# A change to a kernel

A Trainium2 kernel in raw Bass. Each change is traced through the code before it is run; then its result is given, and at the end why.

## The inputs

The reference program's inputs, by name, type and shape:

~~~text
x: float32 [3125, 128]
src: int32 [103125]
dst: int32 [103125]
edge_attr_4: float32 [103125, 4]
edge_attr_8: float32 [103125, 8]
edge_type_32: int32 [103125]
edge_weight1: float32 [103125, 1]
node_vec1: float32 [3125, 1]
L0_gnn_w_lin1_s: float32 [32, 32]
L0_gnn_w_lin1_v: float32 [32, 32]
L0_gnn_fc_w1: float32 [8, 64]
L0_gnn_fc_w2: float32 [64, 128]
L0_gnn_w_lin2_s: float32 [64, 32]
L0_gnn_w_lin2_v: float32 [64, 32]
L1_gnn_weight: float32 [8, 128, 128]
L1_gnn_w_comp: float32 [32, 8]
L1_gnn_bias_param: float32 [128]
~~~

## The kernel

This version passes the check below. Parts that the changes do not touch are left out, as marked.

~~~python
import concourse.bass as bass
from concourse import mybir
from contextlib import ExitStack
FP32 = mybir.dt.float32
BF16 = mybir.dt.bfloat16
I32 = mybir.dt.int32
ALU = mybir.AluOpType
ACT = mybir.ActivationFunctionType
AX = mybir.AxisListType
NODES = 3125
FEAT = 128
EDGES = 103125
MUL = 32
HID = 64
BASES = 8
RELS = 32
NB = 125
BLOCKS = NODES // NB
GB = 5
GROUPS = BLOCKS // GB
WIN = 24
HALF = 512
K = HALF // 128
H = 2
TILES = H * K
CHUNK = H * HALF
CHUNKS = -(-EDGES // CHUNK)
TAIL = EDGES - (CHUNKS - 1) * CHUNK
TAIL1 = TAIL - HALF
LAST = CHUNKS - 1
PAIRS = CHUNKS // 2
assert HALF < TAIL < CHUNK and CHUNKS % 2 == 1 and CHUNKS <= 128
WINDOWS = -(-NODES // WIN)
ACC_N = NODES + WIN - 1
COEF = 4
QA = 4
QB = 3
Q = QA + QB
EPS = 1e-5
SILU_NORM = 1.6791767923989418
NUM_NEIGHBORS = 16.0
FC1_SCALE = 8 ** -0.5
LIN2_SCALE = MUL ** -0.5 * SILU_NORM * HID ** -0.5 * NUM_NEIGHBORS ** -0.5 * (2 * MUL) ** -0.5
INV_SQRT3 = 3.0 ** -0.5
PAD_LOW = -1.0
PAD_HIGH = 8192.0
def gnn_two_layers(nc, x, src, dst, ea4, ea8, etype, eweight, lin1_s, lin1_v, fc1, fc2, lin2_s, lin2_v,
                   weight, w_comp, bias, table0, table1, out):
    ctx = ExitStack()
    with ctx:
        def sb(name, shape, dt):
            return ctx.enter_context(nc.sbuf_tensor(name, shape, dt))
        def sem(name):
            return ctx.enter_context(nc.semaphore(name))
        ident = sb("ident", [128, 128], FP32)
# ... lines 56 to 77 left out
        hn = sb("hn", [NB, 2, GB, FEAT], FP32)
        hT = sb("hT", [FEAT, 2, GB, NB], FP32)
        rows_out = sb("rows_out", [NB, 2, GB, FEAT], FP32)
        acc = [sb(f"acc{n}", [FEAT, ACC_N], FP32) for n in range(2)]
        acc_y = sb("acc_y", [FEAT, NODES], FP32)
        src_t = sb("src_t", [128, CHUNKS, TILES], I32)
        rel_t = sb("rel_t", [128, CHUNKS, TILES], FP32)
        ew_t = sb("ew_t", [128, CHUNKS, TILES], FP32)
        et_rows = sb("et_rows", [CHUNKS, CHUNK], BF16)
# ... lines 87 to 95 left out
        general = sb("general", [1, 1], I32)
        ea8_c = sb("ea8_c", [128, 2, H, K * 8], FP32)
        ea4_c = sb("ea4_c", [128, 2, H, K * COEF], FP32)
        idx_c = sb("idx_c", [128, 2, TILES], I32)
        got = sb("got", [128, 2, TILES, FEAT], FP32)
        xT = sb("xT", [TILES * 8, 2, 128], FP32)
        hid = sb("hid", [128, 2, TILES // 2, 128], FP32)
        onehot = sb("onehot", [128, 2, TILES, WIN], FP32)
# ... lines 104 to 110 left out
        src_f = rows[:, 0:1024]
# ... lines 112 to 118 left out
        psum = ctx.enter_context(nc.psum_tensor("psum", [128, 8, 512], FP32))
# ... lines 120 to 130 left out
        cast = sem("cast")
        consts_f = sem("consts_f")
# ... lines 133 to 149 left out
            def __init__(self, n):
                self.stat = sem(f"stat{n}")
                self.aggr = sem(f"aggr{n}")
                self.var = sem(f"var{n}")
                self.root = sem(f"root{n}")
                self.inv = sem(f"inv{n}")
                self.nmr = sem(f"nmr{n}")
                self.normed = sem(f"normed{n}")
                self.stored = [sem(f"stored{n}_0"), sem(f"stored{n}_1")]
        n0, n1 = Norm(0), Norm(1)
        class Pass:
            def __init__(self, n):
                self.idx_ready = sem(f"idx_ready{n}")
                self.gathered = [sem(f"gathered{n}_0"), sem(f"gathered{n}_1")]
                self.onehot = sem(f"onehot{n}")
                self.oc_done = sem(f"oc_done{n}")
                self.agg_done = sem(f"agg_done{n}")
                self.sums_copied = sem(f"sums_copied{n}")
                self.out_done = sem(f"out_done{n}")
                self.acc_done = sem(f"acc_done{n}")
        p0, p1 = Pass(0), Pass(1)
        gather_turn = sem("gather_turn")
# ... lines 172 to 175 left out
        silu_done = sem("silu_done")
        w_done = sem("w_done")
        prod_done = sem("prod_done")
        sel_ready = sem("sel_ready")
        typ_done = sem("typ_done")
        typ1_done = sem("typ1_done")
        cf_done = sem("cf_done")
# ... lines 183 to 190 left out
        N_WEIGHTS = TILES + 2 + 8 + K + 2 + 1
        EARLY_POOL = 5
        AGG0 = 6
        OUT_BANK = 7
        IN_BANKS = ((0, 3), (3, 2))
        def in_bank(bank, n):
            return psum[:, bank, 0:n * 128].rearrange("p (b f) -> p b f", b=n)
        def blocks_of(t, g, n=GB):
            return t.rearrange("(b p) f -> p b f", p=NB)[:, bass.ds(g * GB, n), :]
        def chunks_done(i, r):
            return r * CHUNKS + i + 1
        def slot_uses(slot, m, r):
            return r * (PAIRS + 1 - slot) + m + 1
        def ea_loads(slot, m, r, loads):
            return 16 * (r * (PAIRS + 3 if slot == 0 else PAIRS) + m + loads)
        def pairs_done(m, r):
            return r * (PAIRS + 1) + m + 1
        def pairs(eng, first, body, last):
            first(0, 0, 0)
            first(1, 1, 0)
            with eng.Fori(1, PAIRS) as m:
                for s in range(2):
                    body(m * 2 + s, s, m)
            last(LAST, 0, PAIRS)
        block = ctx.enter_context(nc.Block())
        @block.sync
        def _(sp):
            def load_x(g):
                sp.dma_start(xs[:, g * GB:(g + 1) * GB, :], blocks_of(x, g)).then_inc(x_in[g], 16)
            def load_rows(row, t, arrived):
                full = LAST * CHUNK
                sp.dma_start(row[0:LAST, :], t[0:full].rearrange("(c e) -> c e", e=CHUNK)).then_inc(arrived, 16)
                sp.dma_start(row[LAST:CHUNKS, 0:TAIL], t[full:EDGES].rearrange("(c e) -> c e", c=1)).then_inc(arrived, 16)
# ... lines 224 to 248 left out
            for g in range(K):
                sp.dma_start(wc_bd[RELS * g:RELS * (g + 1), BASES * g:BASES * (g + 1)], w_comp).then_inc(w_in, 16)
            sp.dma_start(w_base[:, 0:4, :], weight[0:4].rearrange("b i o -> i b o")).then_inc(w_in, 16)
            sp.dma_start(w_base[:, 4:8, :], weight[4:8].rearrange("b i o -> i b o")).then_inc(w_in, 16)
            sp.dma_start(bias_c[:, :], bias.rearrange("(f a) -> f a", a=1)).then_inc(w_in, 16)
            for g in range(GROUPS):
                sp.wait_ge(t0_rows, 2 * (g + 1))
                sp.dma_start(blocks_of(table0, g), rows_out[:, g % 2, :, :]).then_inc(n0.stored[g % 2], 16)
            def load(i, s, m, r):
                a8 = ea8[bass.ds(i * CHUNK, CHUNK), :].rearrange("(h p k) c -> p h (k c)", h=H, k=K)
                a4 = ea4[bass.ds(i * CHUNK, CHUNK), :].rearrange("(h p k) c -> p h (k c)", h=H, k=K)
                sp.dma_start(ea8_c[:, s, :, :], a8).then_inc(ea8_in[s], 16)
                sp.dma_start(ea4_c[:, s, :, :], a4).then_inc(ea4_in[s], 16)
            def load_after(i, s, m, r):
                sp.wait_ge(xT_done, chunks_done(i - 2, r))
                sp.wait_ge(p0.oc_done, chunks_done(i - 2, r))
                load(i, s, m, r)
            def load_last(r):
                sp.wait_ge(xT_done, chunks_done(LAST - 2, r))
                sp.wait_ge(p0.oc_done, chunks_done(LAST - 2, r))
                a, b, e = LAST * CHUNK, LAST * CHUNK + HALF, EDGES - EDGES % K
                for t, c, buf, s_in in ((ea8, 8, ea8_c, ea8_in[0]), (ea4, COEF, ea4_c, ea4_in[0])):
                    sp.dma_start(buf[:, 0, 0, :], t[a:b, :].rearrange("(p k) c -> p (k c)", k=K)).then_inc(s_in, 16)
                    sp.dma_start(buf[0:TAIL1 // K, 0, 1, :], t[b:e, :].rearrange("(p k) c -> p (k c)", k=K)).then_inc(s_in, 16)
                    sp.dma_start(buf[TAIL1 // K:TAIL1 // K + 1, 0, 1, 0:(TAIL1 % K) * c],
                                 t[e:EDGES, :].rearrange("(p k) c -> p (k c)", p=1)).then_inc(s_in, 16)
            def load_pass(r):
                load(0, 0, 0, r)
                load(1, 1, 0, r)
                with sp.Fori(1, PAIRS) as m:
                    for s in range(2):
                        load_after(m * 2 + s, s, m, r)
                load_last(r)
            load_pass(0)
            sp.wait_ge(tables, 1)
            many = sp.value_load(general[0:1, 0:1], min_val=0, max_val=1)
            with sp.If(many > 0):
# ... lines 286 to 288 left out
            for g in range(GROUPS):
                sp.wait_ge(n1.normed, (g + 1) * GB)
                sp.dma_start(blocks_of(table1, g), hn[:, g % 2, :, :]).then_inc(n1.stored[g % 2], 16)
            for g in range(GROUPS):
                sp.wait_ge(y_add, 2 * (g + 1))
# ... lines 294 to 297 left out
        def _(pool):
            for n, (row, pad) in enumerate(((src_i, 0), (dst_i, int(PAD_LOW)), (ew_f, 0.0), (et_i, 0))):
                if n:
                    pool.wait_ge(id0, n)
                nc.gpsimd.memset(row[96:CHUNKS, :], pad).then_inc(id0, 1)
            pool.wait_ge(id0, 4)
            nc.gpsimd.memset(lin1[:, :], 0.0).then_inc(zeroed, 1)
            nc.gpsimd.memset(ident[:, :], 0.0).then_inc(zeroed, 1)
            pool.wait_ge(zeroed, 2)
            nc.gpsimd.affine_select(out=ident[:, :], in_=ident[:, :], compare_op=ALU.not_equal, fill=1.0,
                                    base=0, pattern=[[-1, 128]], channel_multiplier=1).then_inc(const, 1)
            pool.wait_ge(src_in, 32)
            nc.gpsimd.tensor_copy(src_f, src_i).then_inc(cast, 1)
            nc.gpsimd.memset(fc1_bd[:, :, :], 0.0).then_inc(zeroed, 1)
            nc.gpsimd.memset(fc2_bd[:, :], 0.0).then_inc(zeroed, 1)
            nc.gpsimd.memset(wc_bd[:, :], 0.0).then_inc(zeroed, 1)
            nc.gpsimd.iota(iota_i[:, :], pattern=[[1, WIN]], base=0, channel_multiplier=0).then_inc(const, 1)
            for g in range(4):
                pool.wait_ge(const, 2 + g)
                nc.gpsimd.iota(rel_i[32 * g:32 * g + 32, :], pattern=[[1, 1]], base=0,
                               channel_multiplier=1).then_inc(const, 1)
            pool.wait_ge(const, 6)
            nc.gpsimd.memset(ones[:, :], 1.0).then_inc(const, 1)
            nc.gpsimd.memset(lin2[:, :, :], 0.0).then_inc(const, 1)
            pool.wait_ge(et_in, 32)
            nc.gpsimd.tensor_copy(et_rows[:, :], et_i).then_inc(cast, 1)
            for a in acc:
                nc.gpsimd.memset(a[:, :], 0.0).then_inc(acc_zero, 1)
            def gather_pass(p, table, r):
                def gather(i, s, m):
                    pool.wait_ge(p.idx_ready, chunks_done(i, r))
                    pool.sem_inc(gather_turn, 1)
                    for t in range(TILES):
                        pool.indirect_dma_start(
                            out=got[:, s, t, :], out_offset=None, in_=table,
                            in_offset=bass.IndirectOffsetOnAxis(ap=idx_c[:, s, t:t + 1], axis=0),
                        ).then_inc(p.gathered[s], 16)
                pairs(pool, gather, gather, gather)
            def both_paths(p, table):
                gather_pass(p, table, 0)
                many = pool.value_load(general[0:1, 0:1], min_val=0, max_val=1)
                with pool.If(many > 0):
                    with pool.Fori(1, WINDOWS) as r:
                        gather_pass(p, table, r)
            pool.wait_ge(n0.stored[0], 16 * 3)
            pool.wait_ge(n0.stored[1], 16 * 2)
            both_paths(p0, table0)
            pool.wait_ge(n1.stored[0], 16 * 3)
            pool.wait_ge(n1.stored[1], 16 * 2)
            both_paths(p1, table1)
        @block.scalar
        def _(act):
            def root(n, g):
                bl = slice(g * GB, (g + 1) * GB)
                act.wait_ge(n.var, g + 1)
                nc.scalar.activation(std[:, bl], var_eps[:, bl], ACT.Sqrt).then_inc(n.root, 1)
            def normalize(n, g):
                act.wait_ge(n.nmr, g + 1)
                for j in range(GB):
                    b = g * GB + j
                    nc.scalar.activation(hn[:, g % 2, j, :], xs[:, b, :], ACT.Relu, bias=nmr[:, b:b + 1],
                                         scale=rstd[:, b:b + 1]).then_inc(n.normed, 1)
            def copy_t0(g):
                act.wait_ge(t0_mm, (g + 1) * GB)
                if g >= 2:
                    act.wait_ge(n0.stored[g % 2], 16 * (g // 2))
                for a, n in IN_BANKS:
                    nc.scalar.activation(rows_out[:, g % 2, a:a + n, :], in_bank(2 + a // 3, n)[0:NB, :, :],
                                         ACT.Copy).then_inc(t0_rows, 1)
            def copy_table(tab, n):
                for h in range(H):
                    act.wait_ge(tr_done, K * (H * n + h + 1))
                    nc.scalar.activation(
                        tab[:, :, K * h:K * (h + 1)].rearrange("p c k -> p k c"),
                        psum[:, 5 + h, 0:K * CHUNKS].rearrange("p (k c) -> p k c", k=K),
                        ACT.Copy).then_inc(tr_copied, 1)
            def take_list(p, i, s):
                nc.scalar.activation(idx_c[:, s, :], src_t[:, bass.ds(i, 1), :].rearrange("p a t -> p (a t)"),
                                     ACT.Copy).then_inc(p.idx_ready, 1)
            def copy_sums(p, n, bank, i, s, r):
                act.wait_ge(p.agg_done, chunks_done(i, r))
                nc.scalar.activation(sums[:, 0:n, s, :, :].rearrange("p n h w -> p h n w"),
                                     psum[:, bank, 0:H * n * WIN].rearrange("p (h n w) -> p h n w", h=H, n=n),
                                     ACT.Copy).then_inc(p.sums_copied, 1)
# ... lines 382 to 400 left out
            def place(q, part, comp, stage, scale):
                rows_ = slice(MUL * part, MUL * (part + 1))
                dst_ = lin2[rows_, q, 0:MUL] if comp is None else lin2[rows_, q, MUL + comp:FEAT:3]
                nc.scalar.activation(dst_, stage[rows_, :], ACT.Copy, scale=scale).then_inc(lin2_ready, 1)
# ... lines 405 to 413 left out
            def hidden(i, s, r):
                act.wait_ge(xT_done, chunks_done(i, r))
                nc.scalar.activation(xT[:, s, :], psum[0:TILES * 8, 0, s * 128:(s + 1) * 128],
                                     ACT.Copy).then_inc(xT_copied, 1)
                act.wait_ge(hid_done, chunks_done(i, r))
                nc.scalar.activation(hid[:, s, :, :], psum[:, 1, :].rearrange("p (v e) -> p v e", e=128),
                                     ACT.Silu, scale=FC1_SCALE).then_inc(silu_done, 1)
# ... lines 421 to 425 left out
                def step(i, s, m, first=False):
                    hidden(i + 1, 1 - s, r)
                    if not first:
                        copy_sums(p0, Q, AGG0, i - 1, 1 - s, r)
                    act.wait_ge(p0.gathered[s], 16 * TILES * slot_uses(s, m, r))
                    act.wait_ge(prod_done, chunks_done(i, r))
                    take_list(p0, i + 2, s)
                def tail():
                    hidden(LAST, 0, r)
                    copy_sums(p0, Q, AGG0, LAST - 2, 0, r)
                    copy_sums(p0, Q, AGG0, LAST - 1, 1, r)
                    copy_sums(p0, Q, AGG0, LAST, 0, r)
# ... lines 438 to 451 left out
            for g in range(GROUPS):
                root(n1, g)
                if g >= 2:
                    act.wait_ge(n1.stored[g % 2], 16 * (g // 2))
                normalize(n1, g)
            def select(i, s):
                nc.scalar.activation(sel_c[:, s, :], ident_bf[0:CHUNKS, bass.ds(i, 1)].to_broadcast([CHUNKS, 32]),
                                     ACT.Copy).then_inc(sel_ready, 1)
            def edge_pass1(r):
                for s in range(2):
                    take_list(p1, s, s)
                    select(s, s)
                def step(i, s, m, first=False):
                    act.wait_ge(typ_done, chunks_done(i, r))
                    select(i + 2, s)
                    act.wait_ge(p1.gathered[s], 16 * TILES * slot_uses(s, m, r))
                    act.wait_ge(p1.agg_done, chunks_done(i, r))
                    take_list(p1, i + 2, s)
                    copy_sums(p1, BASES, 4 + s, i, s, r)
                step(0, 0, 0)
                step(1, 1, 0)
                with act.Fori(1, PAIRS - 1) as m:
                    for s in range(2):
                        step(m * 2 + s, s, m)
                step(LAST - 2, 0, PAIRS - 1)
                copy_sums(p1, BASES, 5, LAST - 1, 1, r)
                copy_sums(p1, BASES, 4, LAST, 0, r)
            edge_pass1(0)
            many = act.value_load(general[0:1, 0:1], min_val=0, max_val=1)
# ... lines 481 to 485 left out
            for g in range(GROUPS):
                cols = slice(g * GB * NB, (g + 1) * GB * NB)
                nc.scalar.activation(acc_y[:, cols], acc[1][:, cols], ACT.Relu, bias=bias_c[:, :]).then_inc(y_relu, 1)
        @block.vector
        def _(dve):
            def statistics(n, g):
                if g:
                    dve.wait_ge(n.aggr, g * GB)
                for j in range(GB):
                    nc.vector.bn_stats(stats[:, j, :], xs[:, g * GB + j, :]).then_inc(n.stat, 1)
                for j in range(GB):
                    dve.wait_ge(n.stat, g * GB + j + 1)
                    nc.vector.bn_aggr(mv[:, g * GB + j, :], stats[:, j, :]).then_inc(n.aggr, 1)
                bl = slice(g * GB, (g + 1) * GB)
                dve.wait_ge(n.aggr, (g + 1) * GB)
                nc.vector.tensor_scalar_add(var_eps[:, bl], mv[:, bl, 1], EPS).then_inc(n.var, 1)
            def factors(n, g):
                bl = slice(g * GB, (g + 1) * GB)
                dve.wait_ge(n.root, g + 1)
                nc.vector.reciprocal(rstd[:, bl], std[:, bl]).then_inc(n.inv, 1)
                dve.wait_ge(n.inv, g + 1)
                nc.vector.scalar_tensor_tensor(out=nmr[:, bl], in0=mv[:, bl, 0], scalar=-1.0, in1=rstd[:, bl],
                                               op0=ALU.mult, op1=ALU.mult).then_inc(n.nmr, 1)
            def copy_hT(g):
                dve.wait_ge(tp_done, (g + 1) * GB)
                if g >= 2:
                    dve.wait_ge(t0_mm, (g - 1) * GB)
                for a, n in IN_BANKS:
                    nc.vector.tensor_copy(hT[:, g % 2, a:a + n, :],
                                          in_bank(a // 3, n)[:, :, 0:NB]).then_inc(hT_copied, 1)
            for g in range(GROUPS):
                dve.wait_ge(x_in[g], 16)
# ... lines 518 to 521 left out
                    copy_hT(g - 2)
            factors(n0, GROUPS - 1)
            copy_hT(GROUPS - 2)
            dve.wait_ge(const, 8)
            nc.vector.tensor_copy(iota_w[:, :], iota_i[:, :]).then_inc(consts_f, 1)
            nc.vector.tensor_copy(rel_id[:, :], rel_i[:, :]).then_inc(consts_f, 1)
            nc.vector.tensor_copy(ident_bf[:, :], ident[:, :]).then_inc(consts_f, 1)
            dve.wait_ge(dst_in, 32)
            nc.vector.tensor_copy(dst_f, dst_i).then_inc(d_step, 1)
# ... lines 531 to 533 left out
            nc.vector.tensor_reduce(dmax[:, :], halves, AX.X, ALU.max).then_inc(d_step, 1)
            nc.vector.tensor_scalar(dst_hi, dst_f, 0.0, PAD_HIGH, ALU.is_lt, ALU.mult).then_inc(d_step, 1)
            dve.wait_ge(d_step, 3)
            nc.vector.tensor_tensor(dst_hi, dst_hi, dst_f, ALU.add).then_inc(d_step, 1)
# ... lines 538 to 565 left out
            def one_hot(p, i, s, r, free):
                if free:
                    dve.wait_ge(p.agg_done, chunks_done(i - 2, r))
                rel = rel_t[:, bass.ds(i, 1), :].rearrange("p a t -> p (a t)").unsqueeze(2)
                nc.vector.tensor_tensor(onehot[:, s, :, :], rel.broadcast_to([128, TILES, WIN]),
                                        iota_w[:, :].unsqueeze(1).broadcast_to([128, TILES, WIN]),
                                        ALU.is_equal).then_inc(p.onehot, 1)
            def spread(p, coefs, n, s, i, r):
                dve.wait_ge(p.onehot, chunks_done(i, r))
                o = oc[:, s, 0:TILES * n * WIN].rearrange("p (t n w) -> p t n w", t=TILES, n=n)
                nc.vector.tensor_tensor(o, coefs.unsqueeze(3).broadcast_to([128, TILES, n, WIN]),
                                        onehot[:, s, :, :].unsqueeze(2).broadcast_to([128, TILES, n, WIN]),
                                        ALU.mult).then_inc(p.oc_done, 1)
            def accumulate(p, a, m, r, slots=2):
                firsts = [dve.value_load(wmin[0:1, bass.ds(m * 2 + s, 1), h:h + 1].rearrange("p a b -> p (a b)"),
                                         min_val=0, max_val=NODES - 1) for s in range(slots) for h in range(H)]
                dve.wait_ge(p.out_done, pairs_done(m, r))
                for n, first in enumerate(firsts):
                    if not (isinstance(m, int) and m == 0 and n == 0 and isinstance(r, int) and r == 0):
                        dve.wait_ge(p.acc_done, (r * CHUNKS + m * 2) * H + n)
                    window = a[:, bass.ds(first, WIN)]
                    nc.vector.tensor_tensor(window, window, psum[:, OUT_BANK, n * WIN:(n + 1) * WIN],
                                            ALU.add).then_inc(p.acc_done, 1)
# ... lines 589 to 615 left out
            def shift_windows(by, done):
                nc.vector.tensor_scalar_add(rel_t[:, :, :], rel_t[:, :, :], float(-by)).then_inc(shifted, 1)
                nc.vector.tensor_scalar_add(wmin_f[:, :, :], wmin_f[:, :, :], float(by)).then_inc(shifted, 1)
# ... lines 619 to 629 left out
            def add_transposed(g, transposed, to, other, added):
                dve.wait_ge(transposed, (g + 1) * GB)
                for a, n in IN_BANKS:
                    bl = slice(g * GB + a, g * GB + a + n)
                    nc.vector.tensor_tensor(to(g, a, n), in_bank(2 * (g % 2) + a // 3, n)[0:NB, :, :], other[:, bl, :],
                                            ALU.add).then_inc(added, 1)
            for g in range(GROUPS):
                add_transposed(g, l0_tp, lambda g, a, n: xs[:, g * GB + a:g * GB + a + n, :], xs, l0_add)
                dve.wait_ge(l0_add, 2 * (g + 1))
                statistics(n1, g)
                if g:
                    factors(n1, g - 1)
            factors(n1, GROUPS - 1)
            def type_rows(i, s, r):
                dve.wait_ge(typ_done, chunks_done(i, r))
                nc.vector.tensor_scalar(typ1[:, s, :], psum[:, 2 * s, 0:H * 128], rel_id[:, :], None,
                                        ALU.is_equal).then_inc(typ1_done, 1)
            def edges1(i, s, m, r, free=True):
                one_hot(p1, i, s, r, free)
                dve.wait_ge(cf_done, chunks_done(i, r))
                cf = psum[:, 1 + 2 * s, 0:TILES * BASES].rearrange("p (t b) -> p t b", b=BASES)
                ew = ew_t[:, bass.ds(i, 1), :].rearrange("p a t -> p (a t)").unsqueeze(2)
                nc.vector.tensor_tensor(coef[:, s, :, :], cf, ew.broadcast_to([128, TILES, BASES]),
                                        ALU.mult).then_inc(coef_done, 1)
                dve.wait_ge(coef_done, chunks_done(i, r))
                spread(p1, coef[:, s, :, :], BASES, s, i, r)
            def edge_pass1(r):
                type_rows(0, 0, r)
                edges1(0, 0, 0, r, False)
                type_rows(1, 1, r)
                edges1(1, 1, 0, r, False)
                type_rows(2, 0, r)
                edges1(2, 0, 1, r)
                type_rows(3, 1, r)
                edges1(3, 1, 1, r)
                type_rows(4, 0, r)
                accumulate(p1, acc[1], 0, r)
                with dve.Fori(2, PAIRS) as m:
                    edges1(m * 2, 0, m, r)
                    type_rows(m * 2 + 1, 1, r)
                    edges1(m * 2 + 1, 1, m, r)
                    type_rows(m * 2 + 2, 0, r)
                    accumulate(p1, acc[1], m - 1, r)
                edges1(LAST, 0, PAIRS, r)
                accumulate(p1, acc[1], PAIRS - 1, r)
                accumulate(p1, acc[1], PAIRS, r, 1)
                dve.wait_ge(p1.acc_done, H * chunks_done(LAST, r))
            edge_pass1(0)
            many = dve.value_load(general[0:1, 0:1], min_val=0, max_val=1)
            with dve.If(many > 0):
                with dve.Fori(1, WINDOWS) as r:
                    shift_windows(-WIN, None)
                    dve.wait_ge(shifted, 3 * (WINDOWS - 1) + r * 3 - 1)
                    nc.vector.tensor_copy(wmin[:, :, :], wmin_f[:, :, :]).then_inc(shifted, 1)
                    dve.wait_ge(shifted, 3 * (WINDOWS - 1) + r * 3)
                    nc.vector.tensor_scalar_add(narrow[0:1, :], narrow[0:1, :], 0.0).then_inc(tables1, 1)
                    edge_pass1(r)
# ... lines 687 to 692 left out
        def _(pe):
# ... lines 694 to 708 left out
            def count_wide():
                pe.wait_ge(d_step, 8)
                nc.tensor.matmul(psum[:, 7, 0:1], ones[0:CHUNKS, :], nwide[:, :], start=True, stop=True)\
                    .then_inc(cnt_done, 1)
# ... lines 713 to 736 left out
            def turn_attributes(i, s, m, r, loads=1):
                pe.wait_ge(ea8_in[s], ea_loads(s, m, r, loads))
                pe.sem_inc(turn_turn, 1)
                nc.tensor.transpose(psum[0:TILES * 8, 0, s * 128:(s + 1) * 128],
                                    ea8_c[:, s, :, :].rearrange("p h c -> p (h c)"), ident[:, :]).then_inc(xT_done, 1)
            def hidden(i, s, r):
                pe.wait_ge(xT_copied, chunks_done(i, r))
                for v in range(TILES // 2):
                    last = nc.tensor.matmul(psum[:, 1, v * 128:(v + 1) * 128], fc1_bd[:, v, :], xT[:, s, :],
                                            start=True, stop=True)
                last.then_inc(hid_done, 1)
# ... lines 748 to 769 left out
            def outputs(p, n, w, m, r, slots=2):
                pe.wait_ge(p.sums_copied, r * CHUNKS + m * 2 + slots)
                if not (isinstance(m, int) and m == 0):
                    pe.wait_ge(p.acc_done, (r * CHUNKS + m * 2) * H)
                for q in range(n):
                    last = nc.tensor.matmul(psum[:, OUT_BANK, 0:slots * H * WIN], w[:, q, :],
                                            sums[:, q, 0:slots, :, :].rearrange("p s h w -> p (s h w)"),
                                            start=(q == 0), stop=(q == n - 1))
                last.then_inc(p.out_done, 1)
# ... lines 779 to 788 left out
                def even(m):
                    turn_attributes(m * 2 + 1, 1, m, r)
                    edge_weights(m * 2, 0, r, True)
                    hidden(m * 2 + 1, 1, r)
                    sums0(m * 2 - 1, 1, r, True)
                def odd(m, loads=1):
                    turn_attributes(m * 2 + 2, 0, m + 1, r, loads)
                    edge_weights(m * 2 + 1, 1, r, True)
                    outputs(p0, Q, lin2, m - 1, r)
                    hidden(m * 2 + 2, 0, r)
                    sums0(m * 2, 0, r, True)
# ... lines 800 to 830 left out
            def spread_types(i, s, r):
                pe.wait_ge(sel_ready, chunks_done(i, r))
                for k in range(K):
                    last = nc.tensor.matmul(psum[32 * k:32 * k + 32, 2 * s, 0:H * 128], sel_c[:, s, :],
                                            et_rows[:, k:CHUNK:K], start=True, stop=True)
                last.then_inc(typ_done, 1)
            def coefficients(i, s, r):
                pe.wait_ge(typ1_done, chunks_done(i, r))
                for h in range(H):
                    last = nc.tensor.matmul(psum[:, 1 + 2 * s, 32 * h:32 * (h + 1)],
                                            typ1[:, s, 128 * h:128 * (h + 1)], wc_bd[:, :], start=True, stop=True)
                last.then_inc(cf_done, 1)
            def sums1(i, s, m, r, free):
                pe.wait_ge(p1.gathered[s], 16 * TILES * slot_uses(s, m, r))
                pe.wait_ge(p1.oc_done, chunks_done(i, r))
                if free:
                    pe.wait_ge(p1.sums_copied, chunks_done(i - 2, r))
                n = BASES * WIN
                for h in range(H):
                    for k in range(K):
                        t = h * K + k
                        last = nc.tensor.matmul(psum[:, 4 + s, h * n:(h + 1) * n], got[:, s, t, :],
                                                oc[:, s, t * n:(t + 1) * n], start=(k == 0), stop=(k == K - 1))
                last.then_inc(p1.agg_done, 1)
            def edge_pass1(r):
                spread_types(0, 0, r)
                spread_types(1, 1, r)
                coefficients(0, 0, r)
                spread_types(2, 0, r)
                coefficients(1, 1, r)
                sums1(0, 0, 0, r, False)
                def even(m, free=True):
                    spread_types(m * 2 + 1, 1, r)
                    coefficients(m * 2, 0, r)
                    sums1(m * 2 - 1, 1, m - 1, r, free)
                def odd(m):
                    spread_types(m * 2 + 2, 0, r)
                    coefficients(m * 2 + 1, 1, r)
                    outputs(p1, BASES, w_base, m - 1, r)
                    sums1(m * 2, 0, m, r, True)
                even(1, False)
                odd(1)
                with pe.Fori(2, PAIRS) as m:
                    even(m)
                    odd(m)
                coefficients(LAST, 0, r)
                sums1(LAST - 1, 1, PAIRS - 1, r, True)
                outputs(p1, BASES, w_base, PAIRS - 1, r)
                sums1(LAST, 0, PAIRS, r, True)
                outputs(p1, BASES, w_base, PAIRS, r, 1)
            edge_pass1(0)
            many = pe.value_load(general[0:1, 0:1], min_val=0, max_val=1)
# ... lines 883 to 889 left out
_INS = ["x", "src", "dst", "edge_attr_4", "edge_attr_8", "edge_type_32", "edge_weight1", "L0_gnn_w_lin1_s",
        "L0_gnn_w_lin1_v", "L0_gnn_fc_w1", "L0_gnn_fc_w2", "L0_gnn_w_lin2_s", "L0_gnn_w_lin2_v",
        "L1_gnn_weight", "L1_gnn_w_comp", "L1_gnn_bias_param"]
def kernel(**inputs):
# ... lines 894 to 897 left out
    arrays, args = {}, []
    for name in _INS:
# ... lines 900 to 903 left out
        args.append(nc.dram_tensor(f"in_{name}", a.shape, mybir.dt.from_np(a.dtype), kind="ExternalInput").ap())
    for name in ("table0", "table1"):
        args.append(nc.dram_tensor(name, [NODES, FEAT], FP32, kind="Internal").ap())
    args.append(nc.dram_tensor("out_0", [NODES, FEAT], FP32, kind="ExternalOutput").ap())
    gnn_two_layers(nc, *args)
    r = _run(nc, [arrays], core_ids=[0])
    return r.results[0]["out_0"]
~~~

## The check

Each version is built for the chip and then run in the instruction-level simulator with its race detector on. The run must end, and the outputs must be finite and agree with the reference within bounds. A version can fail by a data race, a semaphore race, a deadlock, NaN or inf, wrong values, a read of memory that it has not written, or a refusal by the build. The simulator fills memory that was never written with NaN and refuses most reads of bytes that still belong to an earlier tile.

## Change 1, to the kernel above

~~~diff
--- before.py
+++ after.py
@@ -3,6 +3,7 @@
 from contextlib import ExitStack
 FP32 = mybir.dt.float32
 BF16 = mybir.dt.bfloat16
+FP16 = mybir.dt.float16
 I32 = mybir.dt.int32
 ALU = mybir.AluOpType
 ACT = mybir.ActivationFunctionType
@@ -36,6 +37,13 @@
 QA = 4
 QB = 3
 Q = QA + QB
+PICK_T = TILES - 1
+PICK_SCALE = 4096.0
+MID_NODE = NODES // 2
+PICK_HALVES = ((0, 13), (13, BLOCKS))
+assert PICK_SCALE * FEAT ** 0.5 < 65504 and MID_NODE < 2048
+GOT = 4
+QUADS = CHUNKS // GOT
 EPS = 1e-5
 SILU_NORM = 1.6791767923989418
 NUM_NEIGHBORS = 16.0
@@ -45,7 +53,7 @@
 PAD_LOW = -1.0
 PAD_HIGH = 8192.0
 def gnn_two_layers(nc, x, src, dst, ea4, ea8, etype, eweight, lin1_s, lin1_v, fc1, fc2, lin2_s, lin2_v,
-                   weight, w_comp, bias, table0, table1, out):
+                   weight, w_comp, bias, table0, table1, src_row, out):
     ctx = ExitStack()
     with ctx:
         def sb(name, shape, dt):
@@ -80,6 +88,14 @@
         rows_out = sb("rows_out", [NB, 2, GB, FEAT], FP32)
         acc = [sb(f"acc{n}", [FEAT, ACC_N], FP32) for n in range(2)]
         acc_y = sb("acc_y", [FEAT, NODES], FP32)
+        table_16 = sb("table_16", [NB, BLOCKS, 2, FEAT], FP16)
+        node_id = sb("node_id", [NB, BLOCKS], FP32)
+        node_i = sb("node_i", [NB, BLOCKS], I32)
+        src_16 = sb("src_16", [CHUNKS, 128], FP16)
+        src_b = sb("src_b", [NB, CHUNKS * 128], FP16)
+        is_src = sb("is_src", [NB, BLOCKS, 2 * 128], FP16)
+        pickT = sb("pickT", [FEAT, 2 * 128], FP32)
+        picked = sb("picked", [128, 2, FEAT], FP32)
         src_t = sb("src_t", [128, CHUNKS, TILES], I32)
         rel_t = sb("rel_t", [128, CHUNKS, TILES], FP32)
         ew_t = sb("ew_t", [128, CHUNKS, TILES], FP32)
@@ -96,8 +112,8 @@
         general = sb("general", [1, 1], I32)
         ea8_c = sb("ea8_c", [128, 2, H, K * 8], FP32)
         ea4_c = sb("ea4_c", [128, 2, H, K * COEF], FP32)
-        idx_c = sb("idx_c", [128, 2, TILES], I32)
-        got = sb("got", [128, 2, TILES, FEAT], FP32)
+        idx_c = sb("idx_c", [128, GOT, TILES], I32)
+        got = sb("got", [128, GOT, TILES, FEAT], FP32)
         xT = sb("xT", [TILES * 8, 2, 128], FP32)
         hid = sb("hid", [128, 2, TILES // 2, 128], FP32)
         onehot = sb("onehot", [128, 2, TILES, WIN], FP32)
@@ -160,7 +176,7 @@
         class Pass:
             def __init__(self, n):
                 self.idx_ready = sem(f"idx_ready{n}")
-                self.gathered = [sem(f"gathered{n}_0"), sem(f"gathered{n}_1")]
+                self.gathered = [sem(f"gathered{n}_{s}") for s in range(GOT)]
                 self.onehot = sem(f"onehot{n}")
                 self.oc_done = sem(f"oc_done{n}")
                 self.agg_done = sem(f"agg_done{n}")
@@ -176,6 +192,16 @@
         silu_done = sem("silu_done")
         w_done = sem("w_done")
         prod_done = sem("prod_done")
+        src16_ready = sem("src16_ready")
+        src16_out = sem("src16_out")
+        src_b_in = sem("src_b_in")
+        hi_done = sem("hi_done")
+        lo_done = sem("lo_done")
+        is_src_done = sem("is_src_done")
+        pick_done = sem("pick_done")
+        pickT_copied = sem("pickT_copied")
+        turned = sem("turned")
+        picked_in = sem("picked_in")
         sel_ready = sem("sel_ready")
         typ_done = sem("typ_done")
         typ1_done = sem("typ1_done")
@@ -192,6 +218,7 @@
         EARLY_POOL = 5
         AGG0 = 6
         OUT_BANK = 7
+        PICK_BANK = 6
         IN_BANKS = ((0, 3), (3, 2))
         def in_bank(bank, n):
             return psum[:, bank, 0:n * 128].rearrange("p (b f) -> p b f", b=n)
@@ -203,6 +230,12 @@
             return r * (PAIRS + 1 - slot) + m + 1
         def ea_loads(slot, m, r, loads):
             return 16 * (r * (PAIRS + 3 if slot == 0 else PAIRS) + m + loads)
+        def quad_uses(k, q, r):
+            return r * (QUADS + (k == 0)) + q + 1
+        def tiles_in(k, q, r):
+            return 16 * PICK_T * quad_uses(k, q, r) + (16 * r if k == 0 else 0)
+        def picks(m, r):
+            return r * PAIRS + m + 1
         def pairs_done(m, r):
             return r * (PAIRS + 1) + m + 1
         def pairs(eng, first, body, last):
@@ -251,6 +284,8 @@
             sp.dma_start(w_base[:, 0:4, :], weight[0:4].rearrange("b i o -> i b o")).then_inc(w_in, 16)
             sp.dma_start(w_base[:, 4:8, :], weight[4:8].rearrange("b i o -> i b o")).then_inc(w_in, 16)
             sp.dma_start(bias_c[:, :], bias.rearrange("(f a) -> f a", a=1)).then_inc(w_in, 16)
+            sp.wait_ge(src16_ready, 1)
+            sp.dma_start(src_row.rearrange("(c e) -> c e", e=128), src_16[:, :]).then_inc(src16_out, 16)
             for g in range(GROUPS):
                 sp.wait_ge(t0_rows, 2 * (g + 1))
                 sp.dma_start(blocks_of(table0, g), rows_out[:, g % 2, :, :]).then_inc(n0.stored[g % 2], 16)
@@ -279,6 +314,8 @@
                     for s in range(2):
                         load_after(m * 2 + s, s, m, r)
                 load_last(r)
+            sp.wait_ge(src16_out, 16)
+            sp.dma_start(src_b[:, :], src_row.partition_broadcast(NB)).then_inc(src_b_in, 16)
             load_pass(0)
             sp.wait_ge(tables, 1)
             many = sp.value_load(general[0:1, 0:1], min_val=0, max_val=1)
@@ -319,6 +356,9 @@
             pool.wait_ge(const, 6)
             nc.gpsimd.memset(ones[:, :], 1.0).then_inc(const, 1)
             nc.gpsimd.memset(lin2[:, :, :], 0.0).then_inc(const, 1)
+            nc.gpsimd.tensor_scalar(src_16[:, :], src_f[:, HALF + K - 1:CHUNK:K], float(-MID_NODE), None,
+                                    ALU.add).then_inc(src16_ready, 1)
+            nc.gpsimd.iota(node_i[:, :], pattern=[[NB, BLOCKS]], base=-MID_NODE, channel_multiplier=1).then_inc(cast, 1)
             pool.wait_ge(et_in, 32)
             nc.gpsimd.tensor_copy(et_rows[:, :], et_i).then_inc(cast, 1)
             for a in acc:
@@ -333,18 +373,33 @@
                             in_offset=bass.IndirectOffsetOnAxis(ap=idx_c[:, s, t:t + 1], axis=0),
                         ).then_inc(p.gathered[s], 16)
                 pairs(pool, gather, gather, gather)
-            def both_paths(p, table):
-                gather_pass(p, table, 0)
-                many = pool.value_load(general[0:1, 0:1], min_val=0, max_val=1)
-                with pool.If(many > 0):
-                    with pool.Fori(1, WINDOWS) as r:
-                        gather_pass(p, table, r)
             pool.wait_ge(n0.stored[0], 16 * 3)
             pool.wait_ge(n0.stored[1], 16 * 2)
-            both_paths(p0, table0)
+            gather_pass(p0, table0, 0)
+            many = pool.value_load(general[0:1, 0:1], min_val=0, max_val=1)
+            with pool.If(many > 0):
+                with pool.Fori(1, WINDOWS) as r:
+                    gather_pass(p0, table0, r)
             pool.wait_ge(n1.stored[0], 16 * 3)
             pool.wait_ge(n1.stored[1], 16 * 2)
-            both_paths(p1, table1)
+            def gather_pass1(r):
+                def gather(i, k, tiles):
+                    pool.wait_ge(p1.idx_ready, chunks_done(i, r))
+                    pool.sem_inc(gather_turn, 1)
+                    for t in range(tiles):
+                        pool.indirect_dma_start(
+                            out=got[:, k, t, :], out_offset=None, in_=table1,
+                            in_offset=bass.IndirectOffsetOnAxis(ap=idx_c[:, k, t:t + 1], axis=0),
+                        ).then_inc(p1.gathered[k], 16)
+                with pool.Fori(0, QUADS) as q:
+                    for k in range(GOT):
+                        gather(q * GOT + k, k, PICK_T)
+                gather(LAST, 0, TILES)
+            gather_pass1(0)
+            many = pool.value_load(general[0:1, 0:1], min_val=0, max_val=1)
+            with pool.If(many > 0):
+                with pool.Fori(1, WINDOWS) as r:
+                    gather_pass1(r)
         @block.scalar
         def _(act):
             def root(n, g):
@@ -453,28 +508,52 @@
                 root(n1, g)
                 if g >= 2:
                     act.wait_ge(n1.stored[g % 2], 16 * (g // 2))
+                    act.wait_ge(lo_done, g - 1)
                 normalize(n1, g)
+                act.wait_ge(n1.normed, (g + 1) * GB)
+                nc.scalar.activation(table_16[:, g * GB:(g + 1) * GB, 0, :], hn[:, g % 2, :, :], ACT.Copy,
+                                     scale=PICK_SCALE).then_inc(hi_done, 1)
             def select(i, s):
                 nc.scalar.activation(sel_c[:, s, :], ident_bf[0:CHUNKS, bass.ds(i, 1)].to_broadcast([CHUNKS, 32]),
                                      ACT.Copy).then_inc(sel_ready, 1)
+            def copy_pick(m, r):
+                act.wait_ge(pick_done, picks(m, r) * 2)
+                nc.scalar.activation(pickT[:, :], psum[:, PICK_BANK, 0:256], ACT.Copy,
+                                     scale=1.0 / PICK_SCALE).then_inc(pickT_copied, 1)
+            def copy_turned(m, r):
+                act.wait_ge(turned, picks(m, r))
+                nc.scalar.activation(picked[:, :, :], psum[:, PICK_BANK, 256:512].rearrange("p (s f) -> p s f", s=2),
+                                     ACT.Copy).then_inc(picked_in, 1)
             def edge_pass1(r):
+                for k in range(GOT):
+                    take_list(p1, k, k)
                 for s in range(2):
-                    take_list(p1, s, s)
                     select(s, s)
-                def step(i, s, m, first=False):
-                    act.wait_ge(typ_done, chunks_done(i, r))
-                    select(i + 2, s)
-                    act.wait_ge(p1.gathered[s], 16 * TILES * slot_uses(s, m, r))
-                    act.wait_ge(p1.agg_done, chunks_done(i, r))
-                    take_list(p1, i + 2, s)
+                copy_pick(0, r)
+                def step(i, s, k, q, more=True, sel=True):
+                    if sel:
+                        act.wait_ge(typ_done, chunks_done(i, r))
+                        select(i + 2, s)
+                    if more:
+                        act.wait_ge(p1.gathered[k], tiles_in(k, q, r))
+                        act.wait_ge(p1.agg_done, chunks_done(i, r))
+                        take_list(p1, i + GOT, k)
                     copy_sums(p1, BASES, 4 + s, i, s, r)
-                step(0, 0, 0)
-                step(1, 1, 0)
-                with act.Fori(1, PAIRS - 1) as m:
-                    for s in range(2):
-                        step(m * 2 + s, s, m)
-                step(LAST - 2, 0, PAIRS - 1)
-                copy_sums(p1, BASES, 5, LAST - 1, 1, r)
+                with act.Fori(0, QUADS - 1) as q:
+                    for k in (0, 2):
+                        m = q * 2 + k // 2
+                        copy_turned(m, r)
+                        step(q * GOT + k, 0, k, q)
+                        copy_pick(m + 1, r)
+                        step(q * GOT + k + 1, 1, k + 1, q)
+                q = QUADS - 1
+                copy_turned(PAIRS - 2, r)
+                step(LAST - 4, 0, 0, q)
+                copy_pick(PAIRS - 1, r)
+                step(LAST - 3, 1, 1, q, more=False)
+                copy_turned(PAIRS - 1, r)
+                step(LAST - 2, 0, 2, q, more=False)
+                step(LAST - 1, 1, 3, q, more=False, sel=False)
                 copy_sums(p1, BASES, 4, LAST, 0, r)
             edge_pass1(0)
             many = act.value_load(general[0:1, 0:1], min_val=0, max_val=1)
@@ -522,6 +601,8 @@
                     copy_hT(g - 2)
             factors(n0, GROUPS - 1)
             copy_hT(GROUPS - 2)
+            dve.wait_ge(cast, 2)
+            nc.vector.tensor_copy(node_id[:, :], node_i[:, :]).then_inc(consts_f, 1)
             dve.wait_ge(const, 8)
             nc.vector.tensor_copy(iota_w[:, :], iota_i[:, :]).then_inc(consts_f, 1)
             nc.vector.tensor_copy(rel_id[:, :], rel_i[:, :]).then_inc(consts_f, 1)
@@ -633,17 +714,35 @@
                     bl = slice(g * GB + a, g * GB + a + n)
                     nc.vector.tensor_tensor(to(g, a, n), in_bank(2 * (g % 2) + a // 3, n)[0:NB, :, :], other[:, bl, :],
                                             ALU.add).then_inc(added, 1)
+            def split(g):
+                dve.wait_ge(hi_done, g + 1)
+                bl = slice(g * GB, (g + 1) * GB)
+                nc.vector.scalar_tensor_tensor(out=table_16[:, bl, 1, :], in0=hn[:, g % 2, :, :], scalar=PICK_SCALE,
+                                               in1=table_16[:, bl, 0, :], op0=ALU.mult,
+                                               op1=ALU.subtract).then_inc(lo_done, 1)
             for g in range(GROUPS):
                 add_transposed(g, l0_tp, lambda g, a, n: xs[:, g * GB + a:g * GB + a + n, :], xs, l0_add)
                 dve.wait_ge(l0_add, 2 * (g + 1))
                 statistics(n1, g)
                 if g:
                     factors(n1, g - 1)
+                if g >= 2:
+                    split(g - 2)
             factors(n1, GROUPS - 1)
+            split(GROUPS - 2)
+            split(GROUPS - 1)
             def type_rows(i, s, r):
                 dve.wait_ge(typ_done, chunks_done(i, r))
                 nc.vector.tensor_scalar(typ1[:, s, :], psum[:, 2 * s, 0:H * 128], rel_id[:, :], None,
                                         ALU.is_equal).then_inc(typ1_done, 1)
+            def source_columns(m, n, r, free):
+                if free:
+                    dve.wait_ge(pick_done, (r * PAIRS + m) * 2 + n - 1)
+                first, end = PICK_HALVES[n]
+                for b in range(first, end):
+                    last = nc.vector.tensor_scalar(is_src[:, b, :], src_b[:, bass.ds(m * 256, 256)],
+                                                   node_id[:, b:b + 1], None, ALU.is_equal)
+                last.then_inc(is_src_done, 1)
             def edges1(i, s, m, r, free=True):
                 one_hot(p1, i, s, r, free)
                 dve.wait_ge(cf_done, chunks_done(i, r))
@@ -654,22 +753,29 @@
                 dve.wait_ge(coef_done, chunks_done(i, r))
                 spread(p1, coef[:, s, :, :], BASES, s, i, r)
             def edge_pass1(r):
-                type_rows(0, 0, r)
-                edges1(0, 0, 0, r, False)
-                type_rows(1, 1, r)
-                edges1(1, 1, 0, r, False)
-                type_rows(2, 0, r)
-                edges1(2, 0, 1, r)
-                type_rows(3, 1, r)
-                edges1(3, 1, 1, r)
-                type_rows(4, 0, r)
-                accumulate(p1, acc[1], 0, r)
-                with dve.Fori(2, PAIRS) as m:
+                def pair(m, pick=True):
                     edges1(m * 2, 0, m, r)
                     type_rows(m * 2 + 1, 1, r)
+                    if pick:
+                        source_columns(m + 1, 0, r, True)
                     edges1(m * 2 + 1, 1, m, r)
                     type_rows(m * 2 + 2, 0, r)
+                    if pick:
+                        source_columns(m + 1, 1, r, True)
                     accumulate(p1, acc[1], m - 1, r)
+                type_rows(0, 0, r)
+                type_rows(1, 1, r)
+                source_columns(0, 0, r, False)
+                source_columns(0, 1, r, False)
+                edges1(0, 0, 0, r, False)
+                edges1(1, 1, 0, r, False)
+                source_columns(1, 0, r, True)
+                source_columns(1, 1, r, True)
+                type_rows(2, 0, r)
+                pair(1)
+                with dve.Fori(2, PAIRS - 1) as m:
+                    pair(m)
+                pair(PAIRS - 1, False)
                 edges1(LAST, 0, PAIRS, r)
                 accumulate(p1, acc[1], PAIRS - 1, r)
                 accumulate(p1, acc[1], PAIRS, r, 1)
@@ -840,8 +946,12 @@
                     last = nc.tensor.matmul(psum[:, 1 + 2 * s, 32 * h:32 * (h + 1)],
                                             typ1[:, s, 128 * h:128 * (h + 1)], wc_bd[:, :], start=True, stop=True)
                 last.then_inc(cf_done, 1)
-            def sums1(i, s, m, r, free):
-                pe.wait_ge(p1.gathered[s], 16 * TILES * slot_uses(s, m, r))
+            def sums1(i, s, m, k4, q, r, free, last_chunk=False):
+                if last_chunk:
+                    pe.wait_ge(p1.gathered[0], tiles_in(0, QUADS, r) + 16)
+                else:
+                    pe.wait_ge(p1.gathered[k4], tiles_in(k4, q, r))
+                    pe.wait_ge(picked_in, picks(m, r))
                 pe.wait_ge(p1.oc_done, chunks_done(i, r))
                 if free:
                     pe.wait_ge(p1.sums_copied, chunks_done(i - 2, r))
@@ -849,34 +959,67 @@
                 for h in range(H):
                     for k in range(K):
                         t = h * K + k
-                        last = nc.tensor.matmul(psum[:, 4 + s, h * n:(h + 1) * n], got[:, s, t, :],
+                        rows_ = got[:, k4, t, :] if t != PICK_T or last_chunk else picked[:, s, :]
+                        last = nc.tensor.matmul(psum[:, 4 + s, h * n:(h + 1) * n], rows_,
                                                 oc[:, s, t * n:(t + 1) * n], start=(k == 0), stop=(k == K - 1))
                 last.then_inc(p1.agg_done, 1)
+            def pick(m, n, r, free):
+                if free and n == 0:
+                    pe.wait_ge(picked_in, picks(m - 1, r))
+                pe.wait_ge(is_src_done, (r * PAIRS + m) * 2 + n + 1)
+                first, end = PICK_HALVES[n]
+                for b in range(first, end):
+                    for part in range(2):
+                        last = nc.tensor.matmul(psum[:, PICK_BANK, 0:256], table_16[:, b, part, :], is_src[:, b, :],
+                                                start=(b == 0 and part == 0), stop=(b == BLOCKS - 1 and part == 1))
+                last.then_inc(pick_done, 1)
+            def turn_picked(m, r):
+                pe.wait_ge(pickT_copied, picks(m, r))
+                for s in range(2):
+                    last = nc.tensor.transpose(psum[:, PICK_BANK, 256 + 128 * s:256 + 128 * (s + 1)],
+                                               pickT[:, 128 * s:128 * (s + 1)], ident[:, :])
+                last.then_inc(turned, 1)
             def edge_pass1(r):
                 spread_types(0, 0, r)
                 spread_types(1, 1, r)
                 coefficients(0, 0, r)
+                pick(0, 0, r, False)
+                pick(0, 1, r, False)
+                turn_picked(0, r)
                 spread_types(2, 0, r)
                 coefficients(1, 1, r)
-                sums1(0, 0, 0, r, False)
-                def even(m, free=True):
+                pick(1, 0, r, True)
+                sums1(0, 0, 0, 0, 0, r, False)
+                pick(1, 1, r, True)
+                def even(m, k, q, free=True):
                     spread_types(m * 2 + 1, 1, r)
                     coefficients(m * 2, 0, r)
-                    sums1(m * 2 - 1, 1, m - 1, r, free)
-                def odd(m):
+                    sums1(m * 2 - 1, 1, m - 1, (k - 1) % GOT, q - (k == 0), r, free)
+                    turn_picked(m, r)
+                def odd(m, k, q, more=True):
                     spread_types(m * 2 + 2, 0, r)
                     coefficients(m * 2 + 1, 1, r)
                     outputs(p1, BASES, w_base, m - 1, r)
-                    sums1(m * 2, 0, m, r, True)
-                even(1, False)
-                odd(1)
-                with pe.Fori(2, PAIRS) as m:
-                    even(m)
-                    odd(m)
+                    if more:
+                        pick(m + 1, 0, r, True)
+                    sums1(m * 2, 0, m, k, q, r, True)
+                    if more:
+                        pick(m + 1, 1, r, True)
+                even(1, 2, 0, False)
+                odd(1, 2, 0)
+                with pe.Fori(1, QUADS - 1) as q:
+                    for k in (0, 2):
+                        even(q * 2 + k // 2, k, q)
+                        odd(q * 2 + k // 2, k, q)
+                q = QUADS - 1
+                even(PAIRS - 2, 0, q)
+                odd(PAIRS - 2, 0, q)
+                even(PAIRS - 1, 2, q)
+                odd(PAIRS - 1, 2, q, False)
                 coefficients(LAST, 0, r)
-                sums1(LAST - 1, 1, PAIRS - 1, r, True)
+                sums1(LAST - 1, 1, PAIRS - 1, 3, q, r, True)
                 outputs(p1, BASES, w_base, PAIRS - 1, r)
-                sums1(LAST, 0, PAIRS, r, True)
+                sums1(LAST, 0, PAIRS, 0, QUADS, r, True, True)
                 outputs(p1, BASES, w_base, PAIRS, r, 1)
             edge_pass1(0)
             many = pe.value_load(general[0:1, 0:1], min_val=0, max_val=1)
@@ -904,6 +1047,7 @@
         args.append(nc.dram_tensor(f"in_{name}", a.shape, mybir.dt.from_np(a.dtype), kind="ExternalInput").ap())
     for name in ("table0", "table1"):
         args.append(nc.dram_tensor(name, [NODES, FEAT], FP32, kind="Internal").ap())
+    args.append(nc.dram_tensor("src_row", [CHUNKS * 128], FP16, kind="Internal").ap())
     args.append(nc.dram_tensor("out_0", [NODES, FEAT], FP32, kind="ExternalOutput").ap())
     gnn_two_layers(nc, *args)
     r = _run(nc, [arrays], core_ids=[0])
~~~

### Trace

1. Hunks in order.
- Constants: FP16, PICK_T=7, PICK_SCALE=4096, MID_NODE=1562, PICK_HALVES, GOT=4, QUADS=25 (CHUNKS=101, PAIRS=50, LAST=100).
- Signature and host: new DRAM scratch src_row [12928] FP16.
- SBUF: table_16, node_id, node_i, src_16, src_b, is_src, pickT, picked; idx_c and got go from 2 to 4 slots.
- Semaphores: gathered gets four; src16_ready, src16_out, src_b_in, hi_done, lo_done, is_src_done, pick_done, pickT_copied, turned, picked_in.
- PICK_BANK=6 and the count helpers.
- Sync: src_16 to src_row, then src_row broadcast to src_b.
- Pool: tensor_scalar to src_16, iota to node_i (one more `cast`), pass-1 gathers of seven tiles in four slots, eight for LAST.
- Scalar: hi part of table_16, copy_pick, copy_turned, new pass-1 order.
- Vector: node_id (one more `consts_f`), split, source_columns, new pass-1 order.
- Tensor: pick, turn_picked, sums1 with picked for tile 7.

2. Are the picked indices right? Tile 7 is h=1, k=3, thus edges 512+4p+3. `src_f[:, HALF + K - 1:CHUNK:K]` is columns 515 to 1023 in steps of 4, 128 values. Subtracting 1562 leaves magnitudes up to 1562, exact in FP16. node_i is 125b+p-1562, and blocks_of puts node 125b+p at partition p, block b. The indices agree.

3. src_16 reads src_f, which Pool wrote under `cast` 1. Between them stand waits such as `pool.wait_ge(const, 6)`, met by iotas issued after the src_f copy. Each Q7 core takes its instructions in order and a completion needs all eight, so the copy has landed. The sync store has `sp.wait_ge(src16_ready, 1)`; that closes it.

4. Does the reload of src_row see the store? `sp.wait_ge(src16_out, 16)` stands before the broadcast DMA, and 16 is the full count. Ordered. Pool's path to src16_ready needs src_in but nothing that sync issues afterwards, so this adds no cycle in the printed lines.

5. Who holds the first read of src_b until the broadcast has landed? The writer is `sp.dma_start(src_b[:, :], src_row.partition_broadcast(NB)).then_inc(src_b_in, 16)`. The reader is `nc.vector.tensor_scalar(is_src[:, b, :], src_b[:, bass.ds(m * 256, 256)], ...)`.
 - source_columns(0, 0, r, False) has free False, so it makes no wait at all. Before it come type_rows(0) and type_rows(1), which wait on typ_done 1 and 2.
 - typ_done comes from spread_types, which waits on sel_ready and reads sel_c and et_rows; nothing of src_b is there.
 - With free True the wait is on pick_done, which comes from pick, which waits on is_src_done: circular with respect to src_b.
 - src_b_in occurs at its creation and at the DMA's increment. No added line waits on it, and unchanged lines cannot name a semaphore that this change creates.

6. Could another chain order it? After the broadcast, sync issues load_pass(0), whose ea8 and ea4 loads raise ea8_in and ea4_in, and those are waited on in pass 0. Thus pass 1 on VectorE is after the completion of later loads from the same queue. The Trainium skill, in its DMA page, says that completion is not FIFO per issuing engine. With 125 partitions the broadcast runs on 5 engines by the page's divisor rule, while the 128-partition loads use up to 16. The strongly ordered increments could be argued to cover the five engines on silicon, yet that same page tells authors to wait on the first DMA's completion semaphore, since the same queue does not order them. No wait in the program takes the broadcast's completion. The write of src_b and VectorE's read are unordered, though in time the DMA will almost surely have finished, so the values would likely be right.

7. Is node_id safe? `dve.wait_ge(cast, 2)` follows src_f (1) and node_i (2); et_rows is 3, later on the same Pool queue. Any waits on `cast` and `consts_f` in left-out lines are not visible, so nothing is concluded there. VectorE reads node_id much later, behind many waits on its own later increments.

8. table_16 and hn: ACT writes hi after `n1.normed`, VectorE writes lo after hi_done. At g=2 ACT waits `lo_done, g - 1` = 1, which is split(0), so hn slot 0 is free. split(0) needs hi_done 1, from ACT's trip 0: no cycle. PE's first pick waits only is_src_done, but that is raised by VectorE instructions behind split on a strict FIFO, and split waited for hi. Closed.

9. Pick handshake. Trip 0: source_columns raises is_src_done to 2, pick gives pick_done 2, copy_pick(0) waits 2, turn_picked waits pickT_copied 1, copy_turned raises picked_in 1. pick(1,0) waits picked_in 1, so bank 6 is not read then. sums1(0) needs picked_in 1 and oc_done 1. copy_pick(1) needs pick_done 4, which needs is_src_done 4, already issued before type_rows(2). Trip m=1: turn_picked(1) follows sums1(1) on PE, so the overwrite of picked waits for its readers. source_columns(2,0) needs pick_done 3, present. A middle trip repeats this. At the end pair(PAIRS-1, False) and odd(..., False) both skip pick 50, and copy_turned(49) is the last. Counts agree.

10. Gathers: lists 0 to 3 first, then i+4; trips 0 to 23 reach list 99, and step(LAST-4) takes list 100 for slot 0. gathered[0] ends at 16·(25·7+8)=2928; sums1 waits tiles_in(0,25,0)+16 = 16·7·26+16 = 2928. Tile 7 of got is read only for LAST. Closed.

11. Operands: FP16 matmul operands in SBUF into FP32 PSUM, 256 columns in one bank; FP32 transposes start at column 256 of the same bank after pickT was copied. Node_id is a [125,1] scalar on the same start quadrant. Legal. Growth is about 61 KiB per partition; the total cannot be formed from the printed lines.

12. Weighing: the one fault found is the unwaited src_b broadcast, present on every schedule as a missing order, met at VectorE's first source_columns. A race detector that follows semaphores should report it before any value is wrong. The residual chance of passing is a detector that lets a later DMA on the same queue stand for the earlier one. The forecast is a data race on src_b.

Verdict before the run: it fails with a data race (chance of passing: 8 in 100).

### Result

The version failed with a semaphore race.

~~~text
SemaphoreRace: The program ends on core 0 but no engine of the core is ordered after these semaphore increments. Wait for each on core 0 before the program ends (a plain Pool drain also waits for Pool's own DMAs):
  semaphore $185 src_b_in: SP (I-111) (incremented it to 16)
~~~

## Trying a fix

Step 5 found it: nothing waits on `src_b_in`, so the increment to 16 that the message gives to SP (I-111, semaphore $185) has no ordered engine. VectorE needs `dve.wait_ge(src_b_in, 16)` before its first `source_columns`; that one place covers every pass.

~~~diff
--- before.py
+++ after.py
@@ -732,4 +732,5 @@
             split(GROUPS - 2)
             split(GROUPS - 1)
+            dve.wait_ge(src_b_in, 16)
             def type_rows(i, s, r):
                 dve.wait_ge(typ_done, chunks_done(i, r))
~~~

The wait takes the full count before any read of `src_b` and orders VectorE after SP's increment. The broadcast precedes `load_pass(0)` and needs only `src16_out` and the table0 stores, none of which waits for pass 1, so no cycle arises. No space is added. The remaining risk is any left-out waits on `cast` or `consts_f`, whose counts the change shifted; later ordered work likely covers them. Chance of passing: 87 in 100.

The patched version passed the check.

The run confirms that the one wait clears the report; the patched version was not run on a chip. The patch cures the fault, since VectorE now takes the broadcast's completion before any read of `src_b`. It gives up a possible overlap of the broadcast with `type_rows(0, 0, r)` and `type_rows(1, 1, r)`, which do not read `src_b`. The wait could stand directly before `source_columns(0, 0, r, False)` instead.

## Why change 1 failed

The rule that decides the case comes from the message: some engine of the core must be ordered after each DMA's semaphore increment before the program ends. It concerns the increment, not the pair of the DMA's write and the read in `source_columns`. Before the change there was no `src_b`: the rows of tile 7 came by gather, and waits on `p1.gathered` took those completions.

For a chip, the Trainium skill's DMA page says that a reader needs the DMA's completion semaphore and that completion is not FIFO per issuing engine. The same page's strongly ordered increment, which lands after every earlier write of that SDMA engine, together with the later awaited loads, may cover the broadcast's engines. No run shown settles whether it always does.

The trace in hindsight. Steps 5 and 6 reached the cause: "No wait in the program takes the broadcast's completion". Step 12 went wrong in naming the class: "A race detector that follows semaphores should report it before any value is wrong". It assumed that the unordered read of `src_b` would be what is reported. No step asked what becomes of an increment that nobody waits on, though step 5 had just established that case. The check lists a semaphore race among the ways to fail but does not define it; the rule about the program's end appears only in the message. Step 6 itself noted that later loads on the same queue might order the data, which should have weakened the data-race forecast. Its sentence that the write of `src_b` and VectorE's read are unordered is not borne out by the message, which speaks only of the increment.

Step 4 said that 16 on `src16_out` orders the reload, and that stands. Step 9's "copy_pick(1) needs pick_done 4" and step 10's 2928 recount correctly. Step 7 left any left-out `cast` and `consts_f` waits open; the patched version passed with those lines unchanged.

To carry over. When a change adds a semaphore increment, look for an engine of the core that is ordered after it before the program ends. If there is none and a DMA makes the increment, expect the increment itself to be reported, even where later traffic on the same queue seems to order the data. Whether the reader of a DMA's data is ordered after its write is a separate question; a wait on the reading engine for the full count answers both.
